# A change to a kernel

A Trainium2 kernel in raw Bass for eight cores. Each change is traced through the code before it is run; then its result is given, and at the end why.

## The inputs

From the reference program:

~~~python
kernel_name = 'mk_conv_preact_d2_conv_nchw512_ab1c07'
_drawn_inputs = setup_inputs
def setup_inputs(seed: int = 0):
    np.random.seed(seed)
    _w = jnp.asarray
    def _rec_inputs():
        import jax
        import jax.numpy as jnp
        _gk = jax.random.key(seed)
        x = -0.0002928 + 1 * jax.random.normal(jax.random.fold_in(_gk, 1), (8, 512, 32, 32), jnp.float32)
        return x
    x = _rec_inputs()
    def _L0_conv_setup():
        import jax, jax.numpy as jnp
        import numpy as np
        DIM = 512
        NUM_HEADS = 8
        KEY_DIM = 64
        VALUE_DIM = 64
        key = jax.random.key(seed)
        k1, k2, k3, k4, k5 = jax.random.split(key, 5)
        s = DIM ** (-0.5)
        x = jax.random.normal(k1, (8, DIM, 32, 32), dtype=jnp.float32)
        query_proj = jax.random.normal(k2, (NUM_HEADS, KEY_DIM, DIM), dtype=jnp.float32) * s
        key_proj = jax.random.normal(k3, (DIM, KEY_DIM), dtype=jnp.float32) * s
        value_proj = jax.random.normal(k4, (DIM, VALUE_DIM), dtype=jnp.float32) * s
        out_proj = jax.random.normal(k5, (DIM, NUM_HEADS, VALUE_DIM), dtype=jnp.float32) * s
        return {'x': x, 'query_proj': query_proj, 'key_proj': key_proj, 'value_proj': value_proj, 'out_proj': out_proj}
    _L0_conv_all = _L0_conv_setup()
    _L0_conv_in = {k: v for k, v in _L0_conv_all.items() if k in ('query_proj', 'key_proj', 'value_proj', 'out_proj', )}
    del _L0_conv_all
    def _L1_conv_setup():
        import jax, jax.numpy as jnp
        import numpy as np
        key = jax.random.key(seed)
        k1, k2, k3, k4, k5 = jax.random.split(key, 5)
        B, Cin, H, W = (64, 512, 28, 28)
        Cout, Rout, Rin, KH, KW = (512, 128, 128, 3, 3)
        scale = 0.05
        return {'x': jax.random.normal(k1, (B, Cin, H, W), dtype=jnp.float32), 'first_factor': jax.random.normal(k2, (Rin, Cin), dtype=jnp.float32) * scale, 'core_tensor': jax.random.normal(k3, (Rout, Rin, KH, KW), dtype=jnp.float32) * scale, 'last_factor': jax.random.normal(k4, (Cout, Rout), dtype=jnp.float32) * scale, 'bias': jax.random.normal(k5, (Cout,), dtype=jnp.float32) * scale}
    _L1_conv_all = _L1_conv_setup()
    _L1_conv_in = {k: v for k, v in _L1_conv_all.items() if k in ('first_factor', 'core_tensor', 'last_factor', 'bias', )}
    del _L1_conv_all
    return {
        "x": x,
        "L0_conv_query_proj": _L0_conv_in["query_proj"],
        "L0_conv_key_proj": _L0_conv_in["key_proj"],
        "L0_conv_value_proj": _L0_conv_in["value_proj"],
        "L0_conv_out_proj": _L0_conv_in["out_proj"],
        "L1_conv_first_factor": _L1_conv_in["first_factor"],
        "L1_conv_core_tensor": _L1_conv_in["core_tensor"],
        "L1_conv_last_factor": _L1_conv_in["last_factor"],
        "L1_conv_bias": _L1_conv_in["bias"],
    }
def setup_inputs(seed=0):
    import zlib
    import numpy as np
    out = dict(_drawn_inputs(seed))
    spreads = {}
    factors = {}
    for name, (base, spread) in spreads.items():
        noise = np.random.default_rng([zlib.crc32(name.encode()), seed]).standard_normal(out[name].shape)
        drawn = base * np.exp(spread * noise) if base else spread * noise
        out[name] = jnp.asarray(drawn.astype(out[name].dtype))
    for name, factor in factors.items():
        out[name] = (out[name] * factor).astype(out[name].dtype)
    return out
~~~

## The kernel

This version passes the check below. Parts that the changes do not touch are left out, as marked.

~~~python
from contextlib import ExitStack
import concourse.bass as bass
from concourse import mybir
F32 = mybir.dt.float32
F32R = mybir.dt.float32r
ALU = mybir.AluOpType
ACT = mybir.ActivationFunctionType
AX = mybir.AxisListType
P = 128
HALF = 512
EPS = 1e-5
def build_program(nc, x, kvq_w, query_w, out_w, first_w, core_w, last_w, bias_w, out):
    _, C, HGT, WID = x.shape
    N = HGT * WID
    CT = C // P
    PAIRS = 1 + query_w.shape[1]
    RANK = last_w.shape[0]
    TAPS = core_w.shape[1] // RANK
    KW = 3
    HALVES = N // HALF
    GROUP = C // 32
    KD = 64
    assert HALVES == 2 and WID == 32 and RANK == P and PAIRS * P == C and TAPS == KW * KW
    UNITS = PAIRS * HALVES
    SUBS = 2 * UNITS
    MT = N // P
# ... lines 27 to 30 left out
    PARTS = 2 * HALVES
    PADW, PADH = WID + 2, HGT + 2
    ROWS = HALF // WID
    BLK = HALF // 2
    BROKEN = SUBS - 2
    QUERIES_AT = {(2 * u - 3, 3): u for u in range(3, UNITS)}
# ... lines 37 to 43 stand in the diff
    FINISHED_LOW_AT = {(15, 0): 0, (15, 1): 1}
    CENTRE_AT, CENTRED_LOW_AT = {(14, 3): 0, (15, 1): 1}, {(15, 0): 0, (15, 2): 1}
    OUT_WEIGHTS_AT = {(2 * p + 6, 0): p for p in range(PAIRS)}
    CORE_WEIGHTS_AT = {(0, 3): 0, (1, 1): 1, (1, 3): 2}
# ... lines 48 to 50 left out
    LAST_WITHIN = {(1, 5): 0, (1, 8): 1, (2, 5): 4, (2, 8): 5}
    LAST_AFTER = [(), (2, 3), range(6, RESULTS)]
    ADDED_BY_POOL = (6, 7)
# ... lines 54 to 60 stand in the diff
        def sb(name, shape, dt=F32):
            return ctx.enter_context(nc.sbuf_tensor(name, shape, dt))
        def sem(name):
            return ctx.enter_context(nc.semaphore(name))
        x1 = sb("x1", [P, CT, N])
        xh, xl = sb("xh", [P, CT, N], F32R), sb("xl", [P, CT, N], F32R)
        qa = sb("qa", [P, 2, 2, HALF], F32R)
        qb = sb("qb", [P, 2, 2, HALF], F32R)
        qs = sb("qs", [P, 2, 2, HALF], F32R)
        ka, kb = sb("ka", [P, N], F32R), sb("kb", [P, N], F32R)
        v1, v2 = sb("v1", [P, MT, P], F32R), sb("v2", [P, MT, P], F32R)
        pf = sb("pf", [P, 2, N])
        ph, pl = sb("ph", [P, 2, N], F32R), sb("pl", [P, 2, N], F32R)
        oth, otl = sb("oth", [P, CT, N], F32R), sb("otl", [P, CT, N], F32R)
        osum = sb("osum", [P, 2, HALF])
        rbc = sb("rbc", [P, 2, HALF])
        onorm = sb("onorm", [P, HALF])
        kvqh, kvql = sb("kvqh", [P, CT, 2 * P], F32R), sb("kvql", [P, CT, 2 * P], F32R)
        wqh, wql = sb("wqh", [P, PAIRS - 1, CT, P], F32R), sb("wql", [P, PAIRS - 1, CT, P], F32R)
        w1h, w1l = sb("w1h", [P, CT, P], F32R), sb("w1l", [P, CT, P], F32R)
        w2h, w2l = sb("w2h", [P, TAPS, P], F32R), sb("w2l", [P, TAPS, P], F32R)
# ... lines 82 to 90 stand in the diff
        nmax = sb("nmax", [P, 2, QT], F32R)
        sumt, rect = sb("sumt", [P, 2, QT]), sb("rect", [P, 2, QT])
        wq_raw = pf[:].rearrange("p a b -> p (a b)")[:, 0:(PAIRS - 1) * C].rearrange(
# ... lines 94 to 99 stand in the diff
        last_kept = [pf[:, 0, 0:HALF // 2], pf[:, 0, HALF // 2:HALF]]
        rect_wide = [core_raw[:, i * QT // 2:(i + 1) * QT // 2, :].rearrange("p a b -> p (a b)").rearrange(
            "p (t n) -> p t n", t=QT) for i in range(2)]
        late_centred, onorm_late = wo_raw[:, 0:CT - 1, :], wo_raw[:, PAIRS - 1, :]
# ... lines 104 to 107 left out
        st = ctx.enter_context(nc.psum_tensor("st", [P, 2, 2, HALF], F32))
        ob = ctx.enter_context(nc.psum_tensor("ob", [P, 2, HALF], F32))
        ring = ctx.enter_context(nc.psum_tensor("ring", [P, 2, HALF], F32))
        st_bank = [st[:, 0, 0, :], st[:, 0, 1, :], st[:, 1, 0, :], st[:, 1, 1, :]]
        kv_bank = st_bank[0:2]
        v_bank = ob[:, 0, :].rearrange("p (m n) -> p m n", n=KD)
        first_max_bank = [st_bank[2], st_bank[3], ob[:, 0, :]]
        sums_bank = ob[:, 0, :].rearrange("p (t n) -> p t n", t=QT)
        rec_bank = [ob[0:KD, 0, :], ob[0:KD, 1, :]]
# ... lines 117 to 123 stand in the diff
        class Norm:
            def __init__(self, name, batches):
# ... lines 126 to 142 stand in the diff
                self.centred_done = sem(name + "_centred_done")
                self.low_pool = sem(name + "_low_pool")
                self.w_hi = sem(name + "_w_hi")
# ... lines 146 to 153 stand in the diff
        kv_made, k_hi, k_lo, kb_done, kv_kept = (sem(n) for n in ("kv_made", "k_hi", "k_lo", "kb_done", "kv_kept"))
        v_turned, v_hi, v_lo = sem("v_turned"), sem("v_hi"), sem("v_lo")
# ... lines 156 to 208 left out
        def ring_bank(item):
            if item[:2] == ("max", 0):
                return first_max_bank[item[2] % 3]
            if item == ("queries", 2):
                return ob[:, 1, :]
            return ring[:, place[item] % 2, :]
# ... lines 215 to 220 left out
        def three_pass(pe, bank, hi_lo_pairs, first=True, final=True):
# ... lines 222 to 230 left out
        def late_slot(t, i):
            return t[:, PAIRS - 1, HALF + i * BLK:HALF + (i + 1) * BLK]
# ... lines 233 to 248 left out
        def piece(n):
            return n // HALVES, half(n % HALVES)
# ... lines 251 to 259 left out
        @block.sync
        def _(sp):
# ... lines 262 to 275 stand in the diff
                row = sub_queries(qb, slice(KD, KD + 1), s).bitcast(F32)
                if s < BROKEN:
                    sp.dma_start(row, nmax[:, s % 2, :].bitcast(F32)).then_inc(max_row, 16)
                else:
                    for a in range(2):
                        sp.dma_start(row[:, a, :], nmax[:, s % 2, 2 * a:2 * a + 2].bitcast(F32)).then_inc(max_row, 16)
            def spread_queries_high(u):
                sp.wait_ge(q_hi, u)
                for a in range(2):
                    src = qs[a * 64:a * 64 + 64, u % 2, 0, :].bitcast(F32)
                    sp.dma_start(qa[0:64, u % 2, a, :].bitcast(F32), src).then_inc(q_spread[a], 16)
                    sp.dma_start(qa[64:128, u % 2, a, :].bitcast(F32), src).then_inc(q_spread[a], 16)
            def spread_queries_low(u):
                sp.wait_ge(q_lo, u)
                for a in range(2):
                    sp.dma_start(qb[0:64, u % 2, a, :].bitcast(F32), qs[a * 64:a * 64 + 64, u % 2, 1, :].bitcast(F32)
                                 ).then_inc(ql_spread, 16)
            max_to_row(0)
# ... lines 294 to 299 stand in the diff
                    spread_queries_low(2)
                if (s - 1, 3) in QUERIES_AT:
# ... lines 302 to 305 left out
                if 1 <= s <= BROKEN:
                    r = (s - 1) % 2
                    sp.wait_ge(o_kept, s)
                    sp.dma_start(sumt[:, r, :], osum[64:65, r, :]).then_inc(sums_turned, 16)
                    sp.wait_ge(rec_done, s)
                    sp.dma_start(bounce[r:r + 1, :].rearrange("o (p c) -> (o p) c", c=QT), rect[:, r, :]
                                 ).then_inc(rec_stored, 16)
                    sp.wait_ge(rec_stored, s * 16)
                    if s == 1:
                        sp.wait_ge(v_lo, 1)
                    sp.dma_start(rbc[0:64, r, :], bounce[r:r + 1, :].to_broadcast([64, HALF])
                                 ).then_inc(rec_spread, 16)
            for n, count in STORED_BY_SYNC:
                sp.wait_ge(last_done, ADDED_BY_DVE.index(n + count - 1) + 1)
                store(sp, n, count)
            sp.wait_ge(out_stored, (len(STORED_BY_SYNC) + 1) * 16)
            sp.wait_ge(max_row, max_rows(SUBS))
            for a in range(2):
                sp.wait_ge(q_spread[a], (UNITS - 1) * 32)
            sp.wait_ge(ql_spread, (UNITS - 1) * 32)
        @block.gpsimd
        def _(pool):
            pool.memset(v1[:].bitcast(F32), 1.0).then_inc(ones_ready, 1)
            pool.memset(neg_avg[:], -1.0 / (GROUP * PARTS)).then_inc(consts_ready, 1)
            pool.wait_ge(consts_ready, 1)
            blocks = neg_avg[:].rearrange("p (g j) -> p g j", j=GROUP)
            pool.affine_select(out=blocks, in_=blocks, compare_op=ALU.is_ge, fill=0.0, base=0,
                               pattern=[[-GROUP, P // GROUP], [0, GROUP]], channel_multiplier=1
                               ).then_inc(consts_ready, 1)
            pool.wait_ge(consts_ready, 2)
            pool.affine_select(out=blocks, in_=blocks, compare_op=ALU.is_ge, fill=0.0, base=GROUP - 1,
# ... lines 337 to 353 stand in the diff
                if c > 0:
                    pool.wait_ge(norm.low_pool, c)
                pool.tensor_scalar(dst, x1[:, c, half(1)], norm.neg_mean[:, c:c + 1], 1.0, ALU.add, ALU.mult
                                   ).then_inc(norm.centred_done, 1)
            def centred_low(norm, c, src):
                pool.wait_ge(norm.centred_done, c + 1)
                pool.wait_ge(norm.high_done, 2 * c + 2)
                pool.tensor_tensor(xl[:, c, half(1)], src, xh[:, c, half(1)].bitcast(F32), ALU.subtract
                                   ).then_inc(norm.low_pool, 1)
            def centre_late(c):
                pool.wait_ge(n2.mean_kept, c + 1)
                pool.tensor_scalar(late_centred[:, c, :], x1[:, c, half(1)], n2.neg_mean[:, c:c + 1], 1.0,
                                   ALU.add, ALU.mult).then_inc(n2.centred_done, 1)
            def split(dst_hi, dst_lo, src, hi_done, lo_done, n):
                pool.tensor_scalar(dst_hi, src, 1.0, 0.0, ALU.mult, ALU.add).then_inc(hi_done, 1)
                pool.wait_ge(hi_done, n)
                pool.tensor_tensor(dst_lo, src, dst_hi.bitcast(F32), ALU.subtract).then_inc(lo_done, 1)
            def normalise(t):
# ... lines 372 to 379 left out
                pool.tensor_tensor(onorm[rows, :], osum[0:64, t % 2, :], rbc[0:64, t % 2, :], ALU.mult
# ... lines 381 to 383 left out
            inverse_deviation(n1, 0)
            centred_low(n1, 0, centred)
            centre(n1, 1, centred)
            centred_low(n1, 1, centred)
            inverse_deviation(n1, 1)
# ... lines 389 to 395 stand in the diff
                               ALU.subtract).then_inc(k_lo_pool, 1)
            pool.wait_ge(q_hi, 1)
            pool.wait_ge(q_kept, 1)
            pool.tensor_tensor(qs[:, 1, 1, :], q_full, qs[:, 1, 0, :].bitcast(F32), ALU.subtract).then_inc(q_lo, 1)
            pool.wait_ge(v_hi, 1)
            pool.wait_ge(v_kept, 1)
            pool.tensor_tensor(v2[:, :, 0:KD], v_full, v1[:, :, 0:KD].bitcast(F32), ALU.subtract).then_inc(v_lo, 1)
            for g in range(G):
# ... lines 404 to 408 left out
                cols = slice(HALF, 2 * HALF)
                pool.tensor_tensor(pl[:, g % 2, cols], pf[:, g % 2, cols],
                                   ph[:, g % 2, cols].bitcast(F32), ALU.subtract).then_inc(low_pool, 1)
# ... lines 412 to 414 left out
                if step in CORE_WEIGHTS_AT:
                    n = CORE_WEIGHTS_AT[step]
                    pool.wait_ge(core_loaded, 16)
                    split(w2h[:, 3 * n:3 * n + 3], w2l[:, 3 * n:3 * n + 3], core_raw[:, 3 * n:3 * n + 3],
                          core_hi, core_lo, n + 1)
                if step in OUT_WEIGHTS_AT:
                    p = OUT_WEIGHTS_AT[step]
                    pool.wait_ge(ring_made, made["queries", PAIRS + p])
# ... lines 423 to 426 left out
                if step in GVAR_AT:
                    inverse_deviation(n2, GVAR_AT[step])
                if step in CENTRE_AT:
                    centre_late(CENTRE_AT[step])
                if step in CENTRED_LOW_AT:
                    c = CENTRED_LOW_AT[step]
                    centred_low(n2, c, late_centred[:, c, :])
# ... lines 434 to 438 left out
            inverse_deviation(n2, 2)
            centred_low(n2, 2, late_centred[:, 2, :])
            inverse_deviation(n2, 3)
            for i, n in enumerate(ADDED_BY_POOL):
                _, _, tile, _ = result(n)
                pool.wait_ge(last_copied, i + 1)
                pool.tensor_tensor(tile, last_kept[i], tile, ALU.add).then_inc(last_pool, 1)
        @block.scalar
        def _(act):
            def hi(dst, src, s):
                act.activation(dst, src, ACT.Copy).then_inc(s, 1)
            def centred_high(norm, c, halves=range(HALVES)):
                act.wait_ge(norm.mean_kept, norm.batch_of(c) + 1)
                for j in halves:
                    act.activation(xh[:, c, half(j)], x1[:, c, half(j)], ACT.Identity,
                                   bias=norm.neg_mean[:, c:c + 1]).then_inc(norm.high_done, 1)
            def scaled_high(norm, c, dst, src):
                act.activation(dst, src, ACT.Copy, scale=norm.rstd[:, c:c + 1]).then_inc(norm.w_hi, 1)
            def queries_high(u):
# ... lines 458 to 462 left out
                        act.wait_ge(q_spread[a], (u - 2) * 32)
                hi(tokens(qs[:, u % 2, 0, :]), pixels(ring_bank(item)), q_hi)
# ... lines 465 to 482 stand in the diff
                               ).then_inc(wq_hi, 1)
            act.wait_ge(ring_made, made["queries", 0])
            first_queries_high(0, slice(0, KD))
            for j in range(HALVES):
# ... lines 487 to 492 left out
            for j in range(HALVES):
# ... lines 494 to 498 left out
            hi(tokens(q_full), pixels(ring_bank(("queries", 1))), q_kept)
# ... lines 500 to 503 left out
            def keep_outputs(s):
# ... lines 505 to 507 left out
                hi(osum[:, s % 2, :], ob[:, s % 2, :], o_kept)
            for s in range(SUBS):
                for k in range(STEPS):
                    g = s * STEPS + k
                    if k == 2 and s >= 1:
# ... lines 513 to 519 stand in the diff
                    scores = st[:, g % 2, :, :].rearrange("p a b -> p (a b)")
                    act.activation(pf[:, g % 2, :], scores, ACT.Exp).then_inc(exp_full, 1)
# ... lines 522 to 530 left out
                    if (s, k) in FACTOR_HIGH_AT:
                        c = FACTOR_HIGH_AT[s, k]
                        act.wait_ge(first_loaded, 16)
                        act.wait_ge(n2.rstd_done, c + 1)
                        scaled_high(n2, c, w1h[:, c, :], first_raw[:, c, :])
                    for c, j in PIXELS_HIGH_AT.get((s, k), ()):
                        centred_high(n2, c, (j,))
# ... lines 538 to 542 left out
            for c in range(2, CT):
                centred_high(n2, c)
                act.wait_ge(n2.rstd_done, c + 1)
                scaled_high(n2, c, w1h[:, c, :], first_raw[:, c, :])
            for j in range(HALVES):
# ... lines 548 to 556 left out
            for i, n in enumerate(ADDED_BY_POOL):
                _, c, _, bank = result(n)
                act.wait_ge(last_made, n + 1)
                act.activation(last_kept[i], bank, ACT.Identity, bias=bias_col[:, c:c + 1]).then_inc(last_copied, 1)
            act.wait_ge(last_pool, len(ADDED_BY_POOL))
            store(act, ADDED_BY_POOL[0], len(ADDED_BY_POOL))
        @block.tensor
# ... lines 564 to 581 stand in the diff
                    if item[2] >= 3:
                        pe.wait_ge(max_read, item[2] - 2)
# ... lines 584 to 587 left out
                kind, *rest = ring_items[n - 2]
                if item == ("max", 1, 0):
                    pe.wait_ge(q0_lo, 2)
                elif item == ("max", 1, 1):
                    pe.wait_ge(q_kept, 1)
                elif kind == "queries":
                    pe.wait_ge(q_lo, rest[0])
                elif kind == "max":
                    pe.wait_ge(max_read, 2 * QT * rest[0] + rest[1] + 1)
# ... lines 597 to 603 stand in the diff
                pair, j = unit_at(u)
                mm = three_pass(pe, ring_bank(("queries", u)),
# ... lines 606 to 618 left out
            def max_scores(s, n):
# ... lines 620 to 630 left out
                pe.matmul(ring_bank(item), max_queries(s, t),
                          ka[:, half(j)], start=True, stop=True).then_inc(ring_made, 1)
            def scores(g, i):
# ... lines 634 to 636 left out
                if i == 0 and g == 0:
                    pe.wait_ge(kb_done, HALVES)
                bank = st[:, g % 2, i, :]
# ... lines 640 to 650 left out
            def outputs(g, i):
                s, m = g // STEPS, 2 * (g % STEPS) + i
                bank, cols = ob[:, s % 2, :], half(i)
# ... lines 654 to 659 left out
                pe.matmul(bank, v1[:, m, :], ph[:, g % 2, cols], start=(m == 0), stop=False)
                pe.matmul(bank, v2[:, m, :], ph[:, g % 2, cols], start=False, stop=False)
                pe.wait_ge((low_dve, low_pool)[i], g + 1)
                mm = pe.matmul(bank, v1[:, m, :], pl[:, g % 2, cols], start=False, stop=(m == MT - 1))
                if i == 1:
                    mm.then_inc(av_made, 1)
            def project_out(n, bank, pairs):
                tok = slice(n * P, (n + 1) * P)
                return three_pass(pe, bank, [(oth[:, p, tok], otl[:, p, tok], *query_weights(p))
                                             for p in pairs], pairs[0] == 0, pairs[-1] == PAIRS - 1)
            def first_factor_tile(c):
                pe.wait_ge(n2.w_hi, c + 1)
# ... lines 672 to 685 left out
                            mm.then_inc(y_made, 1)
            def warm_up(times, bank):
# ... lines 688 to 723 stand in the diff
                    if (s, n) == (0, 0):
                        pe.wait_ge(k_lo, 1)
# ... lines 726 to 728 left out
                else:
                    pe.wait_ge(kv_kept, HALVES)
# ... lines 731 to 734 left out
            def late_bank(n):
                return ring_bank(("partial", n)) if n < 6 else st_bank[n - 6]
# ... lines 737 to 750 left out
            for g in range(G + LAG):
# ... lines 752 to 774 left out
                if (s, k) in PROJECT_AT:
                    n = PROJECT_AT[s, k]
                    ring_bank_free(("project", n))
                    pe.wait_ge(o_lo, PAIRS)
                    pe.wait_ge(wo_lo, PAIRS)
                    project_out(n, ring_bank(("project", n)), range(PAIRS)).then_inc(ring_made, 1)
                if (s, k) in PARTIAL_AT:
                    n = PARTIAL_AT[s, k]
                    ring_bank_free(("partial", n))
                    pe.wait_ge(o_lo, PAIRS + 2)
# ... lines 785 to 789 left out
                if (s, k) == (SUBS, 0):
                    pe.wait_ge(o_lo, PAIRS + 3)
# ... lines 792 to 800 left out
            def last_pair(n):
                project_out(n, late_bank(n), range(PAIRS - 1, PAIRS)).then_inc(op_made, 1)
# ... lines 803 to 826 left out
            def last_factor(n):
                p, c, _, bank = result(n)
# ... lines 829 to 837 left out
                pe.matmul(bank, w3h[:, w], zh[:, pixels], start=True, stop=False)
                pe.matmul(bank, w3l[:, w], zh[:, pixels], start=False, stop=False)
                if c == 0:
                    pe.wait_ge(z_lo, p + 1)
                pe.matmul(bank, w3h[:, w], zl[:, pixels], start=False, stop=True).then_inc(last_made, 1)
# ... lines 843 to 846 left out
            pe.wait_ge(core_lo, len(CORE_WEIGHTS_AT))
            for p, (start, length) in enumerate(PIECES):
                bank = z_bank[p][:, 0:length]
                for t in range(TAPS):
                    if p == 0 and t % (2 * KW) == 0:
                        pe.wait_ge(y_hi, t // (2 * KW) + 1)
                    pe.matmul(bank, w2h[:, t, :], tap(t, yh, p), start=(t == 0), stop=False)
                    pe.matmul(bank, w2l[:, t, :], tap(t, yh, p), start=False, stop=False)
                    if (p, t) in LAST_WITHIN:
                        last_factor(LAST_WITHIN[p, t])
                for t in range(TAPS):
                    if p == 0 and t % (2 * KW) == 0:
                        pe.wait_ge(y_lo, t // (2 * KW) + 1)
                    mm = pe.matmul(bank, w2h[:, t, :], tap(t, yl, p), start=False, stop=(t == TAPS - 1))
# ... lines 861 to 864 left out
        def _(dve):
            def lo(dst, full, high, s):
                return dve.tensor_tensor(dst, full, high.bitcast(F32), ALU.subtract).then_inc(s, 1)
            def statistics(norm, n):
# ... lines 869 to 885 stand in the diff
            def variance(norm, b, bank):
                t = norm.batches[b]
                dve.wait_ge(norm.var_made, b + 1)
# ... lines 889 to 897 stand in the diff
                                         xh[:, c, half(j)].bitcast(F32), ALU.add, ALU.subtract
                                         ).then_inc(norm.low_dve, 1)
            def scaled_low(norm, c, dst, src, high):
                dve.wait_ge(norm.rstd_done, norm.batch_of(c) + 1)
                dve.wait_ge(norm.w_hi, c + 1)
                dve.scalar_tensor_tensor(dst, src, norm.rstd[:, c:c + 1], high.bitcast(F32), ALU.mult, ALU.subtract
                                         ).then_inc(norm.w_lo, 1)
            def first_weights_low(c):
                scaled_low(n1, c, kvql[:, c, :], kvq_raw[:, c, :], kvqh[:, c, :])
            def queries_low(u):
# ... lines 908 to 911 left out
                lo(tokens(qs[:, u % 2, 1, :]), pixels(ring_bank(("queries", u))), tokens(qs[:, u % 2, 0, :]), q_lo)
            def first_queries_low(a):
                rows = slice(a * KD, a * KD + KD)
                dve.wait_ge(q0_hi, 2 * a + 1)
                lo(tokens(qb[0:KD, 0, a, :]), pixels(ring_bank(("queries", 0))[rows]), tokens(qa[rows, 0, a, :]), q0_lo)
# ... lines 917 to 920 left out
            def reduce_max(s, n):
# ... lines 922 to 926 left out
                dve.tensor_reduce(nmax2[:, t, j:j + 1], ring_bank(item), AX.X, ALU.max,
                                  negate=True).then_inc(max_read, 1)
            def join_max(s):
# ... lines 930 to 932 left out
                dve.tensor_reduce(nmax[:, s % 2, :], nmax2[:], AX.X, ALU.min).then_inc(max_done, 1)
            def low(g):
# ... lines 935 to 937 left out
                    dve.wait_ge(av_made, g - 1)
                lo(pl[:, g % 2, 0:HALF], pf[:, g % 2, 0:HALF], ph[:, g % 2, 0:HALF], low_dve)
# ... lines 940 to 968 stand in the diff
            dve.wait_ge(q0_hi, 1)
            dve.tensor_copy(qa[KD:P, 0, 0, :], qa[0:KD, 0, 0, :].bitcast(F32)).then_inc(q0_copied, 1)
# ... lines 971 to 979 left out
            def finished_low(c):
                scaled_low(n2, c, w1l[:, c, :], first_raw[:, c, :], w1h[:, c, :])
                centred_low(n2, c)
            def late_reciprocal(i):
# ... lines 984 to 986 left out
                dve.tensor_copy(rect_wide[i], rect[:, i, :].rearrange("p (t n) -> p t n", n=1).to_broadcast([P, QT, KD])
                                ).then_inc(late_rec_wide, 1)
            def late_normalised(i):
                dve.wait_ge(late_rec_spread, i + 1)
                for a in range(2):
                    mm = dve.tensor_tensor(onorm_late[a * KD:(a + 1) * KD, i * BLK:(i + 1) * BLK],
                                           osum[0:KD, i, a * BLK:(a + 1) * BLK], rec_bank[i][:, a * BLK:(a + 1) * BLK],
                                           ALU.mult)
                mm.then_inc(late_norm, 1)
            def late_low(i):
                dve.wait_ge(o_hi, UNITS + i)
                dve.tensor_tensor(late_slot(otl, i), onorm_late[:, i * BLK:(i + 1) * BLK],
                                  late_slot(oth, i).bitcast(F32), ALU.subtract).then_inc(o_lo, 1)
            for s in range(SUBS + 1):
                for k in range(STEPS):
# ... lines 1002 to 1021 left out
                    if (k == 2 and s >= 4 and s % 2 == 0 and s < SUBS) or (s, k) == (SUBS - 1, 3):
                        u = (s - 4) // 2 if s < SUBS - 1 else UNITS - 2
                        dve.wait_ge(o_hi, u + 1)
                        dve.tensor_tensor(unit_slot(otl, u), onorm[:], unit_slot(oth, u).bitcast(F32), ALU.subtract
# ... lines 1026 to 1031 left out
                    if (s, k) in PROJECT_AT:
                        n = PROJECT_AT[s, k]
                        c, cols = piece(n)
                        dve.wait_ge(ring_made, made["project", n])
                        dve.tensor_tensor(x1[:, c, cols], ring_bank(("project", n)), x1[:, c, cols], ALU.add
                                          ).then_inc(x1_done, 1)
                    if (s, k) in STATS_AT:
# ... lines 1039 to 1048 stand in the diff
                        finished_low(FINISHED_LOW_AT[s, k])
            def add_attention(n):
                c, cols = piece(n)
                dve.wait_ge(op_made, n - 3)
                dve.tensor_tensor(x1[:, c, cols], late_banks[n - 4], x1[:, c, cols], ALU.add).then_inc(x1_done, 1)
# ... lines 1054 to 1056 left out
            late_banks = [ring_bank(("partial", 4)), ring_bank(("partial", 5)), st_bank[0], st_bank[1]]
            add_attention(4)
            late_reciprocal(1)
            add_attention(5)
            late_statistics(4)
# ... lines 1062 to 1078 stand in the diff
            scaled_low(n2, 3, w1l[:, 3, :], first_raw[:, 3, :], w1h[:, 3, :])
            for j in range(HALVES):
                dve.wait_ge(y_hi, j + 1)
# ... lines 1082 to 1085 left out
            for n in ADDED_BY_DVE:
                p, c, tile, bank = result(n)
                dve.wait_ge(last_made, n + 1)
                dve.scalar_tensor_tensor(tile, bank, bias_col[:, c:c + 1], tile, ALU.add, ALU.add).then_inc(last_done, 1)
# ... lines 1090 to 1092 left out
def kernel(x, L0_conv_query_proj, L0_conv_key_proj, L0_conv_value_proj, L0_conv_out_proj,
# ... lines 1094 to 1098 left out
    dim = x.shape[1]
    tiles = dim // P
    def rows_to_partitions(w):
        return np.ascontiguousarray(w.reshape(w.shape[0] // P, P, -1).transpose(1, 0, 2))
    query = np.asarray(L0_conv_query_proj).reshape(tiles, P, tiles, P)
    core = np.asarray(L1_conv_core_tensor)
    weights = {
        "kvq_w": rows_to_partitions(np.concatenate([np.asarray(L0_conv_key_proj), np.asarray(L0_conv_value_proj),
# ... lines 1107 to 1109 left out
        "first_w": rows_to_partitions(np.asarray(L1_conv_first_factor).T),
# ... lines 1111 to 1123 left out
~~~

## The check

Each version is built for the chip and then run in the instruction-level simulator with its race detector on. The run must end, and the outputs must be finite and agree with the reference within bounds. A version can fail by a data race, a semaphore race, a deadlock, NaN or inf, wrong values, a read of memory that it has not written, or a refusal by the build. The simulator fills memory that was never written with NaN and refuses most reads of bytes that still belong to an earlier tile.

## Change 1, to the kernel above

~~~diff
--- before.py
+++ after.py
@@ -37,7 +37,6 @@
     PROJECT_AT = {(12, 2): 0, (13, 0): 1, (13, 2): 2, (14, 0): 3}
     PARTIAL_AT = {(15, 0): 4, (15, 1): 5}
     STATS_AT = {(12, 3): 0, (13, 1): 1, (13, 3): 2, (14, 1): 3}
-    MSUM_AT = {(13, 1): 0, (14, 1): 1}
     MEAN_AT, SPREAD_AT = {(13, 2): 0, (14, 2): 1}, {(13, 2): 0, (14, 2): 1}
     VAR_AT, GVAR_AT = {(13, 3): 0, (14, 3): 1}, {(13, 3): 0, (14, 3): 1}
     FACTOR_HIGH_AT, PIXELS_HIGH_AT = {(14, 3): 0, (15, 1): 1}, {(14, 3): [(0, 0)], (15, 0): [(0, 1), (1, 0)], (15, 1): [(1, 1)]}
@@ -54,7 +53,7 @@
     STORED_BY_SYNC = [(0, 1), (1, 1), (2, 1), (3, 1), (4, 2), (8, 2), (10, 2)]
     Z_LOW_AFTER = {1: 1, 5: 2}
     ADDED_BY_DVE = [n for n in range(RESULTS) if n not in ADDED_BY_POOL]
-    WARM_BEFORE_MEAN, WARM_BEFORE_VARIANCE, WARM_BEFORE_PRODUCTS = (12, 4), 4, 2
+    WARM_FIRST, WARM_BESIDE_NORM = 13, (2, 3, 2, 2, 3, 2)
     WARM_BEFORE_FIRST_FACTOR = 2
     ctx = ExitStack()
     with ctx:
@@ -82,9 +81,9 @@
         w3h, w3l = sb("w3h", [P, C], F32R), sb("w3l", [P, C], F32R)
         wo_raw = sb("wo_raw", [P, PAIRS, C])
         core_raw = sb("core_raw", [P, TAPS, P])
-        first_raw = sb("first_raw", [P, CT, P])
         ident = sb("ident", [P, P])
-        neg_avg = sb("neg_avg", [P, P])
+        neg_avg, avg_var = sb("neg_avg", [P, P]), sb("avg_var", [P, P])
+        eps_part = sb("eps_part", [P, 2 * PARTS])
         bias_col = sb("bias_col", [P, CT])
         neg_half = sb("neg_half", [P, CT])
         nmax2 = sb("nmax2", [P, QT, 2])
@@ -94,6 +93,7 @@
             "p (q t n) -> p q t n", q=PAIRS - 1, t=CT)
         kvq_raw = rbc[:].rearrange("p a b -> p (a b)").rearrange("p (t n) -> p t n", t=CT)
         last_raw = onorm[:]
+        first_raw = core_raw[:, CT:2 * CT, :]
         v_full, q_full = rbc[:, 0, :].rearrange("p (m n) -> p m n", n=KD), rbc[:, 1, :]
         kv_full = osum[:].rearrange("p a b -> p (a b)")
         centred = osum[:, 0, :]
@@ -117,7 +117,7 @@
         y_bank, z_bank = [ob[:, 0, :], ob[:, 1, :]], [*st_bank[0:2], ring[:, 0, :]]
         last_bank = [st_bank[2], st_bank[3], ob[:, 0, :], ob[:, 1, :]]
         x_loaded = [sem(f"x{c}_loaded") for c in range(CT)]
-        kvq_loaded, wq_loaded = sem("kvq_loaded"), sem("wq_loaded")
+        kvq_loaded, wq_loaded = [sem(f"kvq{h}_loaded") for h in range(2)], sem("wq_loaded")
         last_loaded, core_loaded = sem("last_loaded"), sem("core_loaded")
         first_loaded, wo_loaded, bias_loaded = sem("first_loaded"), sem("wo_loaded"), sem("bias_loaded")
         ones_ready, consts_ready = sem("ones_ready"), sem("consts_ready")
@@ -126,17 +126,14 @@
                 self.batches = [slice(*b) for b in batches]
                 self.stats = sb(name + "_stats", [P, CT, PARTS, 3])
                 self.dmean, self.spread = (sb(name + n, [P, CT, PARTS]) for n in ("_dm", "_sp"))
-                self.msum, self.neg_mean, self.vsum, self.gvar, self.rstd = (
-                    sb(name + n, [P, CT]) for n in ("_ms", "_gm", "_vs", "_gv", "_rs"))
+                self.neg_mean, self.vsum, self.rstd = (sb(name + n, [P, CT]) for n in ("_gm", "_vs", "_rs"))
                 self.stat_done = sem(name + "_stat_done")
-                self.msum_done = sem(name + "_msum_done")
                 self.mean_made = sem(name + "_mean_made")
                 self.mean_kept = sem(name + "_mean_kept")
                 self.dev_done = sem(name + "_dev_done")
                 self.spread_done = sem(name + "_spread_done")
                 self.var_made = sem(name + "_var_made")
                 self.vsum_done = sem(name + "_vsum_done")
-                self.var_kept = sem(name + "_var_kept")
                 self.rstd_done = sem(name + "_rstd_done")
                 self.high_done = sem(name + "_high_done")
                 self.low_dve = sem(name + "_low_dve")
@@ -146,8 +143,9 @@
                 self.w_lo = sem(name + "_w_lo")
             def batch_of(self, c):
                 return next(b for b, t in enumerate(self.batches) if t.start <= c < t.stop)
-        n1, n2 = Norm("n1", [(0, 2), (2, 4)]), Norm("n2", [(0, 1), (1, 2), (2, 3), (3, 4)])
-        wq_hi, wq_lo = sem("wq_hi"), sem("wq_lo")
+        n1, n2 = Norm("n1", [(0, 2), (2, 3), (3, 4)]), Norm("n2", [(0, 1), (1, 2), (2, 3), (3, 4)])
+        avg_ready = sem("avg_ready")
+        wq_hi, wq_lo, wq_lo_pool = sem("wq_hi"), sem("wq_lo"), sem("wq_lo_pool")
         wo_hi, wo_lo = sem("wo_hi"), sem("wo_lo")
         core_hi, core_lo = sem("core_hi"), sem("core_lo")
         last_hi, last_lo = sem("last_hi"), sem("last_lo")
@@ -262,14 +260,19 @@
             def load_x(c):
                 sp.dma_start(x1[:, c, :].rearrange("p (o n) -> p o n", o=1),
                              x[0:1, c * P:(c + 1) * P].rearrange("o p h w -> p o (h w)")).then_inc(x_loaded[c], 16)
-            for c in range(CT):
+            def load_weights(h):
+                sp.dma_start(kvq_raw[:, 2 * h:2 * h + 2, :],
+                             kvq_w.rearrange("p (t n) -> p t n", t=CT)[:, 2 * h:2 * h + 2, :] if len(kvq_w.shape) == 2
+                             else kvq_w[:, 2 * h:2 * h + 2, :]).then_inc(kvq_loaded[h], 16)
+            for c in range(CT - 1):
                 load_x(c)
-            sp.dma_start(kvq_raw, kvq_w).then_inc(kvq_loaded, 16)
+            load_weights(0)
+            load_x(CT - 1)
+            load_weights(1)
             sp.dma_start(wq_raw, query_w).then_inc(wq_loaded, 16)
             sp.dma_start(last_raw, last_w).then_inc(last_loaded, 16)
             sp.dma_start(core_raw[:].rearrange("p t n -> p (t n)"), core_w).then_inc(core_loaded, 16)
             sp.dma_start(wo_raw[:], out_w).then_inc(wo_loaded, 16)
-            sp.dma_start(first_raw[:], first_w).then_inc(first_loaded, 16)
             sp.dma_start(bias_col[:], bias_w).then_inc(bias_loaded, 16)
             def max_to_row(s):
                 sp.wait_ge(max_done, s + 1)
@@ -294,6 +297,9 @@
             spread_queries_high(1)
             spread_queries_low(1)
             for s in range(SUBS + 1):
+                if s == 4:
+                    sp.wait_ge(core_lo, len(CORE_WEIGHTS_AT))
+                    sp.dma_start(first_raw, first_w).then_inc(first_loaded, 16)
                 if s == 2:
                     sp.wait_ge(st_made, 2 * STEPS)
                     spread_queries_high(2)
@@ -337,17 +343,18 @@
                                pattern=[[GROUP, P // GROUP], [0, GROUP]], channel_multiplier=-1
                                ).then_inc(consts_ready, 1)
             pool.memset(neg_half[:], -0.5).then_inc(consts_ready, 1)
+            pool.memset(eps_part[:], EPS * N / PARTS).then_inc(consts_ready, 1)
             pool.memset(ident[:], 0.0).then_inc(consts_ready, 1)
-            pool.wait_ge(consts_ready, 5)
+            pool.wait_ge(consts_ready, 6)
             pool.affine_select(out=ident[:], in_=ident[:], compare_op=ALU.not_equal, fill=1.0, base=0,
                                pattern=[[-1, P]], channel_multiplier=1).then_inc(consts_ready, 1)
             pool.memset(v2[:].bitcast(F32), 0.0).then_inc(consts_ready, 1)
             pool.memset(kb[:].bitcast(F32), 1.0).then_inc(consts_ready, 1)
-            pool.wait_ge(consts_ready, 8)
+            pool.wait_ge(consts_ready, 9)
             def inverse_deviation(norm, b):
                 t = norm.batches[b]
-                pool.wait_ge(norm.var_kept, b + 1)
-                pool.tensor_tensor(norm.rstd[:, t], norm.gvar[:, t], neg_half[:, t], ALU.pow
+                pool.wait_ge(norm.vsum_done, b + 1)
+                pool.tensor_tensor(norm.rstd[:, t], norm.vsum[:, t], neg_half[:, t], ALU.pow
                                    ).then_inc(norm.rstd_done, 1)
             def centre(norm, c, dst):
                 pool.wait_ge(norm.mean_kept, norm.batch_of(c) + 1)
@@ -389,7 +396,12 @@
             centre(n1, 2, centred)
             centred_low(n1, 2, centred)
             centre(n1, 3, centred)
+            inverse_deviation(n1, 2)
             centred_low(n1, 3, centred)
+            for c in range(2, CT):
+                pool.wait_ge(wq_hi, c + 1)
+                pool.scalar_tensor_tensor(wql[:, :, c, :], wq_raw[:, :, c, :], n1.rstd[:, c:c + 1],
+                                          wqh[:, :, c, :].bitcast(F32), ALU.mult, ALU.subtract).then_inc(wq_lo_pool, 1)
             pool.wait_ge(k_hi, 2)
             pool.wait_ge(kv_kept, 1)
             pool.tensor_tensor(ka[KD:P, half(1)], kv_full[0:KD, half(1)], ka[0:KD, half(1)].bitcast(F32),
@@ -465,18 +477,19 @@
             def first_queries_high(a, rows):
                 hi(tokens(qa[rows, 0, a, :]), pixels(ring_bank(("queries", 0))[a * 64:a * 64 + 64]), q0_hi)
             def first_weights_high(c):
-                act.wait_ge(kvq_loaded, 16)
+                act.wait_ge(kvq_loaded[c // 2], 16)
                 act.wait_ge(n1.rstd_done, n1.batch_of(c) + 1)
                 scaled_high(n1, c, kvqh[:, c, :], kvq_raw[:, c, :])
+            act.wait_ge(consts_ready, 3)
+            act.activation(avg_var[:], neg_avg[:], ACT.Copy, scale=-float(PARTS) / N).then_inc(avg_ready, 1)
             centred_high(n1, 0)
             centred_high(n1, 1, (0,))
             first_weights_high(0)
             centred_high(n1, 1, (1,))
             first_weights_high(1)
-            centred_high(n1, 2)
-            centred_high(n1, 3)
-            first_weights_high(2)
-            first_weights_high(3)
+            for c in range(2, CT):
+                centred_high(n1, c)
+                first_weights_high(c)
             act.wait_ge(wq_loaded, 16)
             for c in range(CT):
                 act.activation(wqh[:, :, c, :], wq_raw[:, :, c, :], ACT.Copy, scale=n1.rstd[:, c:c + 1]
@@ -513,7 +526,8 @@
                         keep_outputs(s - 1)
                     act.wait_ge(st_made, g + 1)
                     if g == 0:
-                        act.wait_ge(wq_lo, CT)
+                        act.wait_ge(wq_lo, 2)
+                        act.wait_ge(wq_lo_pool, CT - 2)
                     if g >= 2:
                         act.wait_ge(low_dve, g - 1)
                         act.wait_ge(low_pool, g - 1)
@@ -564,18 +578,20 @@
         def _(pe):
             def group_mean(norm, b, bank):
                 t = norm.batches[b]
-                pe.wait_ge(norm.msum_done, b + 1)
-                pe.matmul(bank[:, 0:t.stop - t.start], neg_avg[:], norm.msum[:, t], start=True, stop=True
+                pe.wait_ge(norm.stat_done, t.stop * HALVES)
+                pe.matmul(bank[:, 0:(t.stop - t.start) * PARTS], neg_avg[:], norm.stats[:, t, :, 1], start=True, stop=True
                           ).then_inc(norm.mean_made, 1)
             def variance_within(norm, b, bank):
                 t = norm.batches[b]
+                cols = bank[:, 0:(t.stop - t.start) * PARTS]
                 pe.wait_ge(norm.stat_done, t.stop * HALVES)
-                pe.matmul(bank[:, 0:(t.stop - t.start) * PARTS], neg_avg[:], norm.stats[:, t, :, 2], start=True, stop=False)
+                pe.matmul(cols, avg_var[:], eps_part[:, 0:(t.stop - t.start) * PARTS], start=True, stop=False)
+                pe.matmul(cols, avg_var[:], norm.stats[:, t, :, 2], start=False, stop=False)
             def group_variance(norm, b, bank):
                 t = norm.batches[b]
                 cols = bank[:, 0:(t.stop - t.start) * PARTS]
                 pe.wait_ge(norm.spread_done, b + 1)
-                pe.matmul(cols, neg_avg[:], norm.spread[:, t, :].rearrange("p c q -> p (c q)"), start=False, stop=True
+                pe.matmul(cols, avg_var[:], norm.spread[:, t, :].rearrange("p c q -> p (c q)"), start=False, stop=True
                           ).then_inc(norm.var_made, 1)
             def ring_bank_free(item):
                 if item[:2] == ("max", 0):
@@ -597,7 +613,7 @@
                 elif kind in ("project", "partial"):
                     pe.wait_ge(x1_done, rest[0] + 1)
                 elif kind == "mean":
-                    pe.wait_ge(n2.dev_done, rest[0] + 1)
+                    pe.wait_ge(n2.mean_kept, rest[0] + 1)
                 else:
                     pe.wait_ge(n2.vsum_done, rest[0] + 1)
             def queries_tile(u, c):
@@ -688,36 +704,52 @@
                 for _ in range(times):
                     pe.matmul(bank, v1[:, 0, :], v1[:, 0:HALF // P, :].rearrange("p m n -> p (m n)"),
                               start=True, stop=True)
+            def first_mean(b):
+                if b > 0:
+                    pe.wait_ge(n1.mean_kept, b)
+                group_mean(n1, b, ob[:, 0, :])
+                if b > 0:
+                    pe.wait_ge(n1.vsum_done, b)
+                variance_within(n1, b, ob[:, 1, :])
+            warm = [lambda times=times: warm_up(times, st_bank[3]) for times in WARM_BESIDE_NORM]
             pe.wait_ge(ones_ready, 1)
-            warm_up(WARM_BEFORE_MEAN[0], st_bank[3])
-            pe.wait_ge(consts_ready, 8)
-            group_mean(n1, 0, ob[:, 0, :])
-            variance_within(n1, 0, ob[:, 1, :])
-            warm_up(WARM_BEFORE_VARIANCE, st_bank[3])
+            warm_up(WARM_FIRST, st_bank[3])
+            pe.wait_ge(consts_ready, 9)
+            pe.wait_ge(avg_ready, 1)
+            pe.wait_ge(n1.stat_done, 3)
+            warm[0]()
+            first_mean(0)
+            warm[1]()
             group_variance(n1, 0, ob[:, 1, :])
-            warm_up(WARM_BEFORE_MEAN[1], st_bank[3])
-            pe.wait_ge(n1.mean_kept, 1)
-            group_mean(n1, 1, ob[:, 0, :])
-            pe.wait_ge(n1.vsum_done, 1)
-            variance_within(n1, 1, ob[:, 1, :])
-            warm_up(WARM_BEFORE_PRODUCTS, st_bank[3])
+            warm[2]()
+            pe.wait_ge(n1.stat_done, 5)
+            warm[3]()
+            first_mean(1)
+            warm[4]()
+            pe.wait_ge(n1.w_hi, 1)
+            warm[5]()
+            group_variance(n1, 1, ob[:, 1, :])
             for c in range(CT):
                 pe.wait_ge(n1.w_lo, c + 1)
                 pe.wait_ge(n1.low_dve, c + 1)
                 if c == CT - 1:
                     queries_tile(0, c)
                 keys_values_tile(0, c)
-                if c == 0:
-                    group_variance(n1, 1, ob[:, 1, :])
                 if c < CT - 1:
                     queries_tile(0, c)
+                if c == 1:
+                    first_mean(2)
                 pe.wait_ge(n1.low_pool, c + 1)
                 keys_values_tile(1, c)
+                if c == 1:
+                    group_variance(n1, 2, ob[:, 1, :])
             for kind, *item in head:
                 if kind == "tile":
                     u, c = item
-                    if u == 1:
+                    if u == 1 and c < 2:
                         pe.wait_ge(wq_lo, c + 1)
+                    elif u == 1:
+                        pe.wait_ge(wq_lo_pool, c - 1)
                     queries_tile(u, c)
                 elif kind == "max":
                     s, n = item
@@ -869,17 +901,16 @@
                 c, j = n // HALVES, n % HALVES
                 dve.bn_stats(norm.stats[:, c, 2 * j:2 * j + 2, :].rearrange("p a b -> p (a b)"),
                              x1[:, c, half(j)]).then_inc(norm.stat_done, 1)
-            def mean_sum(norm, b):
+            def mean_and_spread(norm, b, bank):
                 t = norm.batches[b]
-                dve.wait_ge(norm.stat_done, t.stop * HALVES)
-                dve.tensor_reduce(norm.msum[:, t], norm.stats[:, t, :, 1], AX.X, ALU.add).then_inc(norm.msum_done, 1)
-            def spreads(norm, b, bank):
-                t = norm.batches[b]
+                n = t.stop - t.start
                 dve.wait_ge(norm.mean_made, b + 1)
-                dve.tensor_copy(norm.neg_mean[:, t], bank[:, 0:t.stop - t.start]).then_inc(norm.mean_kept, 1)
+                dve.tensor_reduce(norm.neg_mean[:, t], bank[:, 0:n * PARTS].rearrange("p (c q) -> p c q", q=PARTS),
+                                  AX.X, ALU.add).then_inc(norm.mean_kept, 1)
+                dve.wait_ge(norm.mean_kept, b + 1)
                 dve.tensor_tensor(norm.dmean[:, t, :], norm.stats[:, t, :, 1],
-                                  bank[:, 0:t.stop - t.start].rearrange("p (c q) -> p c q", q=1).to_broadcast(
-                                      [P, t.stop - t.start, PARTS]), ALU.add).then_inc(norm.dev_done, 1)
+                                  norm.neg_mean[:, t].rearrange("p (c q) -> p c q", q=1).to_broadcast([P, n, PARTS]),
+                                  ALU.add).then_inc(norm.dev_done, 1)
                 dve.wait_ge(norm.dev_done, b + 1)
                 dve.scalar_tensor_tensor(norm.spread[:, t, :], norm.dmean[:, t, :], float(N // PARTS),
                                          norm.dmean[:, t, :], ALU.mult, ALU.mult).then_inc(norm.spread_done, 1)
@@ -889,9 +920,6 @@
                 dve.tensor_reduce(norm.vsum[:, t],
                                   bank[:, 0:(t.stop - t.start) * PARTS].rearrange("p (c q) -> p c q", q=PARTS),
                                   AX.X, ALU.add).then_inc(norm.vsum_done, 1)
-                dve.wait_ge(norm.vsum_done, b + 1)
-                dve.tensor_scalar(norm.gvar[:, t], norm.vsum[:, t], -float(PARTS) / N, EPS, ALU.mult, ALU.add
-                                  ).then_inc(norm.var_kept, 1)
             def centred_low(norm, c, j=0):
                 dve.wait_ge(norm.high_done, 2 * c + j + 1)
                 dve.scalar_tensor_tensor(xl[:, c, half(j)], x1[:, c, half(j)], norm.neg_mean[:, c:c + 1],
@@ -940,29 +968,30 @@
             def half_statistics(c, j):
                 dve.wait_ge(x_loaded[c], 16)
                 statistics(n1, HALVES * c + j)
-            def tile_statistics(c):
-                for j in range(HALVES):
-                    half_statistics(c, j)
-            tile_statistics(0)
-            tile_statistics(1)
-            mean_sum(n1, 0)
-            tile_statistics(2)
-            spreads(n1, 0, ob[:, 0, :])
+            def first_low(c):
+                centred_low(n1, c)
+                first_weights_low(c)
+            mean_bank, var_bank = ob[:, 0, :], ob[:, 1, :]
+            for c in range(2):
+                half_statistics(c, 0)
+                half_statistics(c, 1)
+            mean_and_spread(n1, 0, mean_bank)
+            half_statistics(2, 0)
+            variance(n1, 0, var_bank)
+            half_statistics(2, 1)
+            centred_low(n1, 0)
+            mean_and_spread(n1, 1, mean_bank)
+            first_weights_low(0)
             half_statistics(3, 0)
-            variance(n1, 0, ob[:, 1, :])
+            variance(n1, 1, var_bank)
+            first_low(1)
             half_statistics(3, 1)
-            mean_sum(n1, 1)
-            centred_low(n1, 0)
-            first_weights_low(0)
-            spreads(n1, 1, ob[:, 0, :])
-            centred_low(n1, 1)
-            variance(n1, 1, ob[:, 1, :])
-            first_weights_low(1)
             centred_low(n1, 2)
-            centred_low(n1, 3)
+            mean_and_spread(n1, 2, mean_bank)
             first_weights_low(2)
-            first_weights_low(3)
-            for c in range(CT):
+            variance(n1, 2, var_bank)
+            first_low(3)
+            for c in range(2):
                 dve.wait_ge(wq_hi, c + 1)
                 dve.scalar_tensor_tensor(wql[:, :, c, :], wq_raw[:, :, c, :], n1.rstd[:, c:c + 1],
                                          wqh[:, :, c, :].bitcast(F32), ALU.mult, ALU.subtract).then_inc(wq_lo, 1)
@@ -1039,10 +1068,8 @@
                         n = STATS_AT[s, k]
                         dve.wait_ge(x1_done, n + 1)
                         statistics(n2, n)
-                    if (s, k) in MSUM_AT:
-                        mean_sum(n2, MSUM_AT[s, k])
                     if (s, k) in SPREAD_AT:
-                        spreads(n2, SPREAD_AT[s, k], ring_bank(("mean", SPREAD_AT[s, k])))
+                        mean_and_spread(n2, SPREAD_AT[s, k], ring_bank(("mean", SPREAD_AT[s, k])))
                     if (s, k) in GVAR_AT:
                         variance(n2, GVAR_AT[s, k], ring_bank(("var", GVAR_AT[s, k])))
                     if (s, k) in FINISHED_LOW_AT:
@@ -1062,17 +1089,15 @@
             late_normalised(1)
             late_statistics(5)
             late_low(1)
-            mean_sum(n2, 2)
-            spreads(n2, 2, st_bank[2])
+            mean_and_spread(n2, 2, st_bank[2])
             add_attention(6)
             late_statistics(6)
             variance(n2, 2, st_bank[3])
             centred_low(n2, 2)
             add_attention(7)
             late_statistics(7)
-            mean_sum(n2, 3)
             scaled_low(n2, 2, w1l[:, 2, :], first_raw[:, 2, :], w1h[:, 2, :])
-            spreads(n2, 3, ring[:, 0, :])
+            mean_and_spread(n2, 3, ring[:, 0, :])
             variance(n2, 3, ring[:, 1, :])
             centred_low(n2, 3)
             centred_low(n2, 3, 1)
~~~

### Trace

**Step 1. Hunks in order.**
- `MSUM_AT` goes. The warm-up constants become 13 and six counts.
- `first_raw` loses its buffer and becomes `core_raw[:, CT:2 * CT, :]`. `avg_var` [P,128] and `eps_part` [P,8] are new.
- `kvq_loaded` becomes two semaphores. `msum`, `gvar`, `msum_done` and `var_kept` go. `avg_ready` and `wq_lo_pool` are new. n1 has batches (0,2), (2,3), (3,4).
- Sync: the weights load in two halves, and `first_w` loads at s == 4.
- Pool: one more `consts_ready` increment, `rstd` from `vsum`, and query weights low for c = 2, 3.
- Scalar: `avg_var` is made, n1 is reordered, and g == 0 waits on two semaphores.
- PE: the mean comes from `stats`, eps goes through a matmul, and the head is reordered.
- DVE: `mean_and_spread`, a new n1 order, `wql` for c = 0, 1 only, and the late calls lose `mean_sum`.

**Step 2. Is the arithmetic the same?** GROUP = 512/32 = 16, PARTS = 4 and N = 1024.
- `neg_avg` holds -1/64 inside a group. The mean matmul gives four columns per tile and the reduction over q adds them, so the result is minus the group mean.
- `avg_var` = (-1/64)(-4/1024) = 1/16384, which is one over 16·1024 elements.
- `eps_part` = EPS·256. Sixteen partitions give EPS/4 per column and four columns give EPS.
- `vsum` is therefore variance plus EPS, positive before `ALU.pow` with -0.5. At most 2·4 = 8 columns are used, the width of `eps_part`. The values agree.

**Step 3. The constants.** `consts_ready` counts neg_avg 1, 2, 3, neg_half 4, eps 5, ident 6, ident select 7, v2 8, kb 9. Both waits, 6 and 9, match. Could Scalar's `wait_ge(consts_ready, 3)` be met by the `neg_half` memset before the second select ends? The Trainium skill's GPSIMD page has each core serve its share of the instructions in order, and an instruction completes only when all eight cores are done. Instruction 4 therefore cannot complete before 3. PE reads `avg_var` behind `pe.wait_ge(avg_ready, 1)`.

**Step 4. Does the alias hurt?** `first_raw` is taps 4..7. The load stands behind `sp.wait_ge(core_lo, len(CORE_WEIGHTS_AT))`, which is 3. Each `split` waits `hi_done` before its low pass, so three low increments mean every read of `core_raw` has ended. Those steps are (0,3), (1,1), (1,3), before s = 4 needs them. `rect_wide` writes taps 0..1 and 2..3, since QT = 4, and so is disjoint. The reader waits `first_loaded` 16, and DVE follows through `w_hi`. Lines 104 to 107 are left out.

**Step 5. The n1 head, run by hand for a cycle.**
- DVE makes `stat_done` 4. PE passes 3 and 4 and makes `mean_made` 1. DVE makes `mean_kept` 1 and `spread_done` 1, then `stat_done` 5. PE makes `var_made` 1, and DVE makes `vsum_done` 1 and `stat_done` 6.
- PE `first_mean(1)` needs `mean_kept` 1, `stat_done` 6 and `vsum_done` 1, all met. DVE's `centred_low(0)` needs `high_done` 1. Then `mean_made` 2 gives `spread_done` 2.
- PE waits `w_hi` 1. Scalar needs `kvq_loaded[0]` and `rstd_done` 1, which Pool makes from `vsum_done` 1. Then `var_made` 2.
- DVE runs variance(1), then `first_low(1)` with `high_done` 3 and `w_hi` 2, then `stat_done` 8. PE at c = 1 has `w_lo` 2. `first_mean(2)` needs `mean_kept` 2, `stat_done` 8 and `vsum_done` 2.
- Tile 2: `high_done` 5 needs `mean_kept` 2. `first_weights_low(2)` needs `w_hi` 3, from `rstd_done` 2 and `kvq_loaded[1]`; Pool makes that rstd after low 1, which needs `high_done` 4. None of this waits for `var_made` 3.
- PE reaches `group_variance(n1, 2)` after `low_pool` 2, then `var_made` 3. Pool's `inverse_deviation(n1, 2)` stands before low 3, and `first_low(3)` after variance(2). No cycle.

**Step 6. Banks in the head.** Is ob bank 0 overwritten while DVE reads it? The reduction is now its only reader, and `pe.wait_ge(n1.mean_kept, b)` covers it. Bank 1 is guarded by `vsum_done`, and its start matmul comes after that wait. Between `variance_within` and `group_variance` PE writes the warm-up bank st_bank[3] and the key/value bank kv_bank[1], never ob bank 1. Later uses of ob follow `w_lo` 4, which lies behind `rstd_done` 3 and hence `vsum_done` 3. The shorter ring wait, `n2.mean_kept`, is sufficient for the same reason: only the reduction reads the bank.

**Step 7. Same-engine reads on DVE.** `neg_mean` is read into `dmean` behind `dve.wait_ge(norm.mean_kept, b + 1)`. `stats` written by DVE are covered because `mean_made` follows PE's `stat_done` wait. Later scalar reads of `neg_mean` sit behind those waits. That settles the stale-scalar hazard which the Trainium skill's Vector page gives.

**Step 8. Query weights.** Pool waits `wq_hi` 3 and 4. Scalar made those after `rstd_done` 3 and `wq_loaded`, so `rstd` and `wq_raw` are visible. PE at u = 1 waits `wq_lo` 1, 2 for c = 0, 1 and `wq_lo_pool` 1, 2 for c = 2, 3. `wq_raw` lies in `pf`, overwritten by the first exp; Scalar waits `wq_lo` 2 and `wq_lo_pool` 2 first. Scalar's `wq_hi` work never waits for Pool's new block, so no cycle forms.

**Step 9. Is Pool's operand form legal?** `pool.scalar_tensor_tensor` is a form no printed Pool line used before; Pool's centred low values take a `tensor_scalar` and then a `tensor_tensor`, where DVE takes one instruction. All operands are SBUF, start at partition 0 and match as [P,3,128]. The Trainium skill does not say whether Pool takes this instruction. The doubt stays open, with no printed line showing a refusal.

**Step 10. The second norm.** `group_mean(n2, 0)` needs `stat_done` 2, from DVE steps (12,3) and (13,1), ahead of DVE's `mean_made` wait at (13,2). Batch 1 needs 4, reached at (14,1), ahead of (14,2). In the late part, batch 2 needs 6: `late_statistics(4)` and `(5)` precede `mean_and_spread(n2, 2, ...)`. Batch 3 needs 8: statistics 6 and 7 precede it. PE's late lines are left out; `dev_done` is still incremented should they wait on it.

**Step 11. Loads and space.** `kvq_raw[:, 2h:2h+2, :]` matches its [P,2,256] source half, and consumers take `kvq_loaded[c // 2]`. SBUF shrinks: 2048 bytes go and 544 bytes come.

**Step 12. Weighing.** No race, cycle or wrong value was found. The riskiest new access is the DMA into the aliased `first_raw`, closed by `sp.wait_ge(core_lo, len(CORE_WEIGHTS_AT))` and the disjoint taps. The remaining risk is a refusal of Pool's three-operand instruction. The forecast is a pass.

Verdict before the run: it passes the check (chance of passing: 70 in 100).

### Result

The version was refused by the build.

~~~text
ValueError: I-308: Engine Pool is invalid for TensorScalarPtr instruction. Must be DVE. A scalar_tensor_tensor runs only on the Vector engine (DVE), and the compiler refuses the program. Use nc.vector.scalar_tensor_tensor
  line 1146, in kernel: build_program(nc, *args)
  line 332, in build_program: @block.gpsimd
  line 403, in _: pool.scalar_tensor_tensor(wql[:, :, c, :], wq_raw[:, :, c, :], n1.rstd[:, c:c + 1],
~~~

## Why change 1 failed

Another version passed the same check. Against the failing version:

~~~diff
--- before.py
+++ after.py
@@ -91,6 +91,8 @@
         sumt, rect = sb("sumt", [P, 2, QT]), sb("rect", [P, 2, QT])
         wq_raw = pf[:].rearrange("p a b -> p (a b)")[:, 0:(PAIRS - 1) * C].rearrange(
             "p (q t n) -> p q t n", q=PAIRS - 1, t=CT)
+        wq_scaled = pf[:].rearrange("p a b -> p (a b)")[:, (PAIRS - 1) * C:(PAIRS - 1) * (C + P)].rearrange(
+            "p (q n) -> p q n", q=PAIRS - 1)
         kvq_raw = rbc[:].rearrange("p a b -> p (a b)").rearrange("p (t n) -> p t n", t=CT)
         last_raw = onorm[:]
         first_raw = core_raw[:, CT:2 * CT, :]
@@ -145,7 +147,7 @@
                 return next(b for b, t in enumerate(self.batches) if t.start <= c < t.stop)
         n1, n2 = Norm("n1", [(0, 2), (2, 3), (3, 4)]), Norm("n2", [(0, 1), (1, 2), (2, 3), (3, 4)])
         avg_ready = sem("avg_ready")
-        wq_hi, wq_lo, wq_lo_pool = sem("wq_hi"), sem("wq_lo"), sem("wq_lo_pool")
+        wq_hi, wq_lo, wq_full, wq_lo_pool = (sem(n) for n in ("wq_hi", "wq_lo", "wq_full", "wq_lo_pool"))
         wo_hi, wo_lo = sem("wo_hi"), sem("wo_lo")
         core_hi, core_lo = sem("core_hi"), sem("core_lo")
         last_hi, last_lo = sem("last_hi"), sem("last_lo")
@@ -398,10 +400,17 @@
             centre(n1, 3, centred)
             inverse_deviation(n1, 2)
             centred_low(n1, 3, centred)
+            pool.wait_ge(wq_loaded, 16)
             for c in range(2, CT):
+                if c > 2:
+                    pool.wait_ge(wq_lo_pool, c - 2)
+                pool.tensor_scalar(wq_scaled, wq_raw[:, :, c, :], n1.rstd[:, c:c + 1], 1.0, ALU.mult, ALU.mult
+                                   ).then_inc(wq_full, 1)
+                pool.wait_ge(wq_full, c - 1)
                 pool.wait_ge(wq_hi, c + 1)
-                pool.scalar_tensor_tensor(wql[:, :, c, :], wq_raw[:, :, c, :], n1.rstd[:, c:c + 1],
-                                          wqh[:, :, c, :].bitcast(F32), ALU.mult, ALU.subtract).then_inc(wq_lo_pool, 1)
+                pool.tensor_tensor(wql[:, :, c, :], wq_scaled, wqh[:, :, c, :].bitcast(F32), ALU.subtract
+                                   ).then_inc(wq_lo_pool, 1)
+            pool.wait_ge(wq_lo_pool, CT - 2)
             pool.wait_ge(k_hi, 2)
             pool.wait_ge(kv_kept, 1)
             pool.tensor_tensor(ka[KD:P, half(1)], kv_full[0:KD, half(1)], ka[0:KD, half(1)].bitcast(F32),
~~~

The added Pool loop `for c in range(2, CT):` issues `pool.scalar_tensor_tensor(wql[:, :, c, :], wq_raw[:, :, c, :], n1.rstd[:, c:c + 1], ...)`. It multiplies by a per-partition scalar and subtracts a tensor in one instruction. The message calls this a `TensorScalarPtr` instruction, says that `Engine Pool is invalid` for it and that it `Must be DVE`, and blames that call inside `@block.gpsimd`. The deciding rule comes from the message: a `scalar_tensor_tensor` runs only on the Vector engine. No shape, value or semaphore count enters. Before the change, DVE's `for c in range(CT):` did this work for all four tiles, so the opcode was legal; the change gave tiles 2 and 3 to Pool with the opcode kept.

The repair cures it. The third hunk writes `wq_scaled` with `pool.tensor_scalar`, waits `wq_full`, then subtracts with `pool.tensor_tensor`, both forms that Pool already uses in the passing kernel. The first hunk places `wq_scaled` in floats 1536 to 1919 of the 2048 in `pf`, beyond `wq_raw`. The second adds the semaphore. The wait on `wq_lo_pool` before tile 3 keeps the scratch from being rewritten early.

On a chip. The build refuses this version, so no program exists and nothing reaches a chip.

The trace in hindsight. Step 9 reached the right line and did not settle it. It wrote that `pool.scalar_tensor_tensor` is "a form no printed Pool line used before", checked only memory, start partition and shape, and left the engine open. Step 12 named a refusal of that instruction as the remaining risk, yet forecast a pass, as if an instruction legal on DVE were legal on Pool. It also ranked the DMA into the aliased `first_raw` as the riskiest new access, while the fault lay in the opcode.

The printed code pointed to this rule: for the same scale-or-shift-then-subtract work, DVE uses one `scalar_tensor_tensor` in `centred_low` and `scaled_low`, while Pool takes two instructions, `centre` with `tensor_scalar` followed by `centred_low` with `tensor_tensor`. The hint is strong, and the message states the rule.

Step 11's count of removed space omits `msum` and `gvar`, 16 bytes per partition each in both norms, 64 in all. Space still shrinks. Step 3's count of nine for `consts_ready` recounts correctly. No second fault was named.

To carry over. When work moves from the Vector engine to Pool, check each opcode against the new engine as well as its operands; `scalar_tensor_tensor` is refused on Pool. Where the code already splits such work in two for Pool, take that as a warning that the fused form may not exist there.
